# Two conditioned transformer blocks over sixteen batches of 128 tokens

A Trainium2 kernel in raw Bass, and a series of changes to it. Each change is traced through the code, then its result is given.

The kernel runs two transformer blocks on 16 batches of 128 tokens by 128 channels. The first block works on four groups of four batches, and the second block's masked attention with 16 heads works on one batch at a time. In that attention each compute engine runs its own `step(b, u)`, which overlaps the scores of batch b with the front of batch b+1 and the back of batch b-1; the first two and last two steps stand outside a `Fori` whose body holds two. The tensor engine does matmuls and transposes, the scalar engine exponentials and copies out of PSUM, the vector engine maxima, normalisation and statistics, and the Pool engine masks, low parts and residuals. Buffers come in pairs chosen by the parity of the batch, and hand-written semaphore counts order every access between engines.

## The inputs

The reference program's inputs, by name, type and shape:

~~~text
x: float32 [16, 128, 128]
cond_1024: float32 [16, 128]
mask_BxS_bk1: bool [16, 128]
L0_cond_norm1_w: float32 [128]
L0_cond_film1_w: float32 [128, 256]
L0_cond_film1_b: float32 [256]
L0_cond_q_w: float32 [128, 128]
L0_cond_q_b: float32 [128]
L0_cond_k_w: float32 [128, 128]
L0_cond_k_b: float32 [128]
L0_cond_v_w: float32 [128, 128]
L0_cond_v_b: float32 [128]
L0_cond_proj_w: float32 [128, 128]
L0_cond_proj_b: float32 [128]
L0_cond_norm2_w: float32 [128]
L0_cond_film2_w: float32 [128, 256]
L0_cond_film2_b: float32 [256]
L0_cond_mlp_w1: float32 [128, 512]
L0_cond_mlp_b1: float32 [512]
L0_cond_mlp_w2: float32 [512, 128]
L0_cond_mlp_b2: float32 [128]
L1_cond_qkv_w: float32 [384, 128]
L1_cond_qkv_b: float32 [384]
L1_cond_proj_w: float32 [128, 128]
L1_cond_proj_b: float32 [128]
L1_cond_fc1_w: float32 [512, 128]
L1_cond_fc1_b: float32 [512]
L1_cond_fc2_w: float32 [128, 512]
L1_cond_fc2_b: float32 [128]
L1_cond_ada_w: float32 [768, 128]
L1_cond_ada_b: float32 [768]
~~~

## The kernel

This version passes the check below. Parts that the changes do not touch are left out, as marked.

~~~python
from contextlib import ExitStack
import concourse.bass as bass
from concourse import mybir
F32 = mybir.dt.float32
F32R = mybir.dt.float32r
BF16 = mybir.dt.bfloat16
I32 = mybir.dt.int32
ALU = mybir.AluOpType
ACT = mybir.ActivationFunctionType
AX = mybir.AxisListType
B, N, C = 16, 128, 128
H, HD = 16, 8
F = 4 * C
FC = F // C
G = 4
EPS = 1e-6
MASKED = -1e9
ROWS = 32
MROW = 12
_W = [("cond", B), ("film1", 2 * C), ("film2", 2 * C), ("cols0", 16), ("q", C), ("k", C), ("vt", C),
      ("proj", C), ("x_end", 0), ("mlp1", F), ("mlp2", F), ("m_end", 0), ("ada", 6 * C),
      ("cols1", 16), ("qkv", 3 * C), ("proj1", C), ("fc1", F), ("fc2", F)]
# ... lines 23 to 26 left out
W_ALL = _n
_R = [("proj_b", C), ("mlp_b2", C), ("qk_b", 2 * C), ("proj1_b", C), ("fc2_b", C), ("gate_b", 2 * C)]
# ... lines 29 to 32 left out
R_ALL = _n
def build(nc, x, weights, rows, mask, mask_t, gates, out):
    with ExitStack() as ctx:
        def sb(name, shape, dt=F32):
            return ctx.enter_context(nc.sbuf_tensor(name, shape, dt))
        def sem(name):
            return ctx.enter_context(nc.semaphore(name))
        W = sb("W", [128, W_ALL])
        R = sb("R", [128, R_ALL])
# ... lines 42 to 92 left out
        turn_k = [sb(f"turn_k{u}", [N, N], F32R) for u in range(2)]
        sel = [sb(f"sel{u}", [128, 4, N], BF16) for u in range(2)]
        xc = [sb(f"xc{u}", [N, C]) for u in range(2)]
        hc = [sb(f"hc{u}", [C, N]) for u in range(2)]
        qbv = [sb(f"qbv{u}", [N, C]) for u in range(2)]
        qk = [sb(f"qk{u}", [N, 2, H, HD]) for u in range(2)]
        qkx = [sb(f"qkx{u}", [N, 2, H, 4, HD]) for u in range(2)]
        qxT = [sb(f"qxT{u}", [128, 4, N], F32R) for u in range(2)]
        kxT = [sb(f"kxT{u}", [128, 4, N], F32R) for u in range(2)]
        qdiag = [sb(f"qdiag{u}", [128, 4, 4, N], F32R) for u in range(2)]
        kdiag = [sb(f"kdiag{u}", [128, 4, 4, N], F32R) for u in range(2)]
        vx = [sb(f"vx{u}", [N, 8 * 64]) for u in range(2)]
        nmax = [sb(f"nmax{u}", [N, 16]) for u in range(2)]
        mrest = [sb(f"mrest{u}", [N, 16]) for u in range(2)]
        nm = [sb(f"nm{u}", [N, 4, 32], BF16) for u in range(2)]
        nmdiag = [sb(f"nmdiag{u}", [128, 4, N], BF16) for u in range(2)]
        pT = [shared[:, 4 * u:4 * u + 4] for u in range(2)]
        oT = [sb(f"oT{u}", [128, 2, N]) for u in range(2)]
        rden = [sb(f"rden{u}", [N, 16]) for u in range(2)]
        on = [sb(f"on{u}", [N, 16, HD]) for u in range(2)]
        onT = [sb(f"onT{u}", [C, N]) for u in range(2)]
        attn = [sb(f"attn{u}", [N, C]) for u in range(2)]
        ps = ctx.enter_context(nc.psum_tensor("ps", [128, 8, 512], F32))
        def bank(i):
            return ps[:, i, :].rearrange("p (g n) -> p g n", g=G)
        def w(name, size=C, at=0):
            a = W_AT[name] + at
            return W[:, a:a + size]
        def row(name, size=C, at=0):
            a = R_AT[name] + at
            return R[:, a:a + size]
        def col(name, j):
            return w(name, 1, j)
        COL = {"q_b": 0, "k_b": 1, "v_b": 2, "n1": 3, "n2": 4, "film1": 5, "film2": 7, "mlp_b1": 9}
        COL1 = {"ada": 0, "v_b": 6, "fc1": 7}
        names = """settled x_in0 x_in1 x_in2 x_in3 w_film w_attn0 w_ada w_mlp0 w_block1 rows_in mask_in gate_out gate_in y_out
            ident_ok half_ok stats_ok film_mm film_one film_ok silu_e silu_one silu_ok
            ada_mm ada_ok gate_mm gate_ok bias_mm wvp_mm wvp_ok bias_ok bcol_ok pbias_ok
            valid_ok mod32_ok selc_ok mterm_ok selbase_ok upto_ok maskb_ok diag_ok c_first c_keep c_turn c_vinit
            a_pow a_xn a_xb a_T a_h a_Q a_K a_V a_qT a_kT a_v a_S a_max a_exp a_PT a_pT a_PV a_rden a_res
            b_pow b_xn b_xb b_T b_h b_M1 b_gelu b_M2 b_res
            c_pow c_xb c_gp c_nv c_sel c_qbv c_xc c_Tx c_h c_QK c_V c_q c_k c_v c_hiq c_hik c_lo c_Tq c_Tk c_qT c_kT c_qd c_kd
            c_S c_max c_nm c_NT c_nmT c_ST c_exp c_PV c_oT c_T2 c_rden c_on c_T3 c_onT c_pr c_at c_res c_st
            d_pow d_xn d_xb d_T d_h d_M1 d_gelu d_M2 d_gm d_gp d_res""".split()
        s = {n: sem(n) for n in names}
        PER_GROUP = 2 * G + 2
        def stats_end(k, g):
            return PER_GROUP * (G * k + g + 1)
        def settled(eng):
            eng.sem_inc(s["settled"], 1)
        def batch(t, b):
            return t[:, bass.ds(b, 1), :].rearrange("p a c -> p (a c)")
        block = ctx.enter_context(nc.Block())
        @block.sync
        def _(sp):
# ... lines 148 to 163 left out
        def _(pe):
            mm = nc.tensor.matmul
            def transposes(dst, src, signal):
                for j in range(G):
                    ins = nc.tensor.transpose(dst[:, j], src[:, j], ident[:])
                ins.then_inc(signal, 1)
            def a_norm(g):
                pe.wait_ge(s["a_xn"], g + 1)
                transposes(bank(0), xn[g % 2], s["a_T"])
            def a_qkv(g):
                u = g % 2
                pe.wait_ge(s["a_h"], g + 1)
                mm(ps[:, 1, :], w("q"), hT[u][:], start=True, stop=True).then_inc(s["a_Q"], 1)
                mm(ps[:, 2, :], w("k"), hT[u][:], start=True, stop=True).then_inc(s["a_K"], 1)
                pe.wait_ge(s["wvp_ok"], 1)
                for j in range(G):
                    ins = mm(bank(3)[:, j], hT[u][:, j], wvp[:], start=True, stop=True, skip_group_check=True)
                ins.then_inc(s["a_V"], 1)
            def a_scores(g):
                u = g % 2
                pe.wait_ge(s["a_qT"], g + 1)
                pe.wait_ge(s["a_kT"], g + 1)
                for j in range(G):
                    ins = mm(bank(4 + 3 * u)[:, j], qT[u][:, j], kT[u][:, j], start=True, stop=True, skip_group_check=True)
                ins.then_inc(s["a_S"], 1)
                pe.wait_ge(s["a_v"], g + 1)
            def a_turn(g):
                pe.wait_ge(s["a_exp"], G * (g + 1))
                transposes(bank(5), p0[g % 2], s["a_PT"])
            def a_weighted(g):
                pe.wait_ge(s["a_pT"], g + 1)
                if g:
                    pe.wait_ge(s["a_res"], G * g)
                for j in range(G):
                    ins = mm(bank(6)[:, j], pT0[g % 2][:, j], v0[g % 2][:, j], start=True, stop=True, skip_group_check=True)
                ins.then_inc(s["a_PV"], 1)
            def m_norm(p, g, t_bank):
                pe.wait_ge(s[p + "xn"], g + 1)
                if g:
                    pe.wait_ge(s[p + "h"], g)
                transposes(bank(t_bank), xn[g % 2], s[p + "T"])
            def m_up(p, g, w1, h_bank, chunks=range(FC)):
                for f in chunks:
                    if f == 0:
                        pe.wait_ge(s[p + "h"], g + 1)
                    if g:
                        pe.wait_ge(s[p + "gelu"], FC * (g - 1) + f + 1)
                    mm(ps[:, h_bank + f, :], w(w1, C, C * f), hT[g % 2][:], start=True, stop=True).then_inc(s[p + "M1"], 1)
            def m_down(p, g, w2, o_bank):
                pe.wait_ge(s[p + "gelu"], FC * (g + 1))
                if g:
                    pe.wait_ge(s["b_res" if p == "b_" else "d_gm"], g)
                for j in range(G):
                    for f in range(FC):
                        ins = mm(bank(o_bank)[:, j], hid[g % 2][:, f, j], w(w2, C, C * f),
                                 start=(f == 0), stop=(f == FC - 1), skip_group_check=True)
                ins.then_inc(s[p + "M2"], 1)
            def front_a(b, u):
                pe.wait_ge(s["c_xc"], b + 1)
                nc.tensor.transpose(ps[:, 6, 0:N], xc[u][:], ident[:]).then_inc(s["c_Tx"], 1)
            def front_b(b, u):
                pe.wait_ge(s["c_h"], b + 1)
                mm(ps[:, 4, 0:2 * C], hc[u][:], w("qkv", 2 * C), start=True, stop=True).then_inc(s["c_QK"], 1)
                mm(ps[:, 7, 0:C], hc[u][:], w("qkv", C, 2 * C), start=True, stop=True).then_inc(s["c_V"], 1)
            def split_rows(u, n, t):
                return qkx[u][:, n].rearrange("n (t r) s d -> n t (r s d)", t=4)[:, t]
            def front_q(b, u):
                pe.wait_ge(s["c_lo"], 2 * b + 1)
                for t in range(4):
                    ins = nc.tensor.transpose(bank(6)[:, t], split_rows(u, 0, t), ident[:])
                ins.then_inc(s["c_Tq"], 1)
            def front_k(b, u):
                pe.wait_ge(s["c_lo"], 2 * b + 2)
                pe.wait_ge(s["c_turn"], b + 1)
                pe.wait_ge(s["c_v"], b + 1)
                for t in range(4):
                    ins = mm(bank(7)[:, t], split_rows(u, 1, t).bitcast(F32R), turn_k[u][:], start=True, stop=True,
                             skip_group_check=True)
                ins.then_inc(s["c_Tk"], 1)
            def scores(b, u, back):
                pe.wait_ge(s["c_qT"], b + 1)
                pe.wait_ge(s["c_kd"], b + 1)
                for t in range(4):
                    if back and t % 2 == 0:
                        pe.wait_ge(s["c_exp"], 2 * b + t // 2 - 1)
                    ins = mm(ps[:, t, :], qxT[u][:, t], kdiag[u][:, t], start=True, stop=True)
                    if t % 2:
                        ins.then_inc(s["c_S"], 1)
            def scores_t(b, u):
                pe.wait_ge(s["c_kT"], b + 1)
                pe.wait_ge(s["c_qd"], b + 1)
                for t in range(4):
                    if t % 2 == 0:
                        pe.wait_ge(s["c_max"], 2 * b + t // 2 + 1)
                    mm(ps[:, t, :], kxT[u][:, t], qdiag[u][:, t], start=True, stop=False, skip_group_check=True)
            def turn_maxima(b, u, front):
                if front:
                    pe.wait_ge(s["c_k"], b + 2)
                pe.wait_ge(s["c_nm"], 4 * b + 4)
                nc.tensor.transpose(ps[:, 4, 256:256 + N // 2].bitcast(BF16), nm[u][:].rearrange("n r k -> n (r k)"),
                                    identb[:]).then_inc(s["c_NT"], 1)
            def subtract_maxima(b, u):
                pe.wait_ge(s["c_nmT"], b + 1)
                pe.wait_ge(s["c_sel"], b + 1)
                for t in range(4):
                    ins = mm(ps[:, t, :], sel[u][:, t], nmdiag[u][:], start=False, stop=True, skip_group_check=True)
                    if t % 2:
                        ins.then_inc(s["c_ST"], 1)
            def weighted(b, u, e):
                pe.wait_ge(s["c_exp"], 2 * b + e + 1)
                if e == 0:
                    pe.wait_ge(s["c_v"], b + 1)
                    if not isinstance(b, int) or b:
                        pe.wait_ge(s["c_at"], b)
                    else:
                        pe.wait_ge(s["b_res"], 4)
                v = vx[u][:].rearrange("n (e j s c) -> n e j s c", e=2, j=4, s=2)
                p = pT[u].rearrange("n (e t) (k s) q -> n e (t k) s q", e=2, k=2)
                for s2 in range(2):
                    for j in range(4):
                        ins = mm(ps[32 * j:32 * j + 32, 5, N * e:N * e + N], v[:, e, j, s2], p[:, e, j, s2],
                                 start=(s2 == 0), stop=(s2 == 1), skip_group_check=True)
                ins.then_inc(s["c_PV"], 1)
            def back_a(b, u):
                pe.wait_ge(s["c_oT"], b + 1)
                for e in range(2):
                    ins = nc.tensor.transpose(ps[:, 5, 128 * e:128 * e + 128], oT[u][:, e], ident[:])
                ins.then_inc(s["c_T2"], 1)
            def back_b(b, u):
                pe.wait_ge(s["c_on"], b + 1)
                nc.tensor.transpose(ps[:, 4, 0:N], on[u][:].rearrange("n h d -> n (h d)"), ident[:]).then_inc(s["c_T3"], 1)
            def back_c(b, u):
                pe.wait_ge(s["c_onT"], b + 1)
                mm(ps[:, 5, 0:C], onT[u][:], w("proj1"), start=True, stop=True).then_inc(s["c_pr"], 1)
            def step(b, u, back=True, front=True, ahead=True):
                scores(b, u, back)
                if front:
                    front_b(b + 1, 1 - u)
                if back:
                    weighted(b - 1, 1 - u, 0)
                    weighted(b - 1, 1 - u, 1)
                scores_t(b, u)
                if back:
                    back_a(b - 1, 1 - u)
                if front:
                    front_q(b + 1, 1 - u)
                turn_maxima(b, u, front)
                subtract_maxima(b, u)
                if back:
                    back_b(b - 1, 1 - u)
                if front:
                    front_k(b + 1, 1 - u)
                if ahead:
                    pe.wait_ge(s["c_qT"], b + 2)
                    front_a(b + 2, u)
                if back:
                    back_c(b - 1, 1 - u)
# ... lines 321 to 327 left out
            pe.wait_ge(s["w_attn0"], 16)
            mm(ps[:, 6, 0:C], w("vt"), w("proj"), start=True, stop=True).then_inc(s["wvp_mm"], 1)
            pe.wait_ge(s["bcol_ok"], 1)
            mm(ps[:, 5, 0:C], bcol[:], w("proj"), start=True, stop=True).then_inc(s["wvp_mm"], 1)
            a_qkv(0)
            a_norm(1)
# ... lines 334 to 353 left out
            for n, j in enumerate((1, 4, 0, 3)):
                ins = mm(ps[:, 6, B * n:B * n + B], w("ada", C, C * j), silu[:], start=(n == 0), stop=True,
                         skip_group_check=True)
            pe.wait_ge(s["upto_ok"], 2)
            pe.wait_ge(s["valid_ok"], 1)
            ins = mm(ps[:, 6, 4 * B:5 * B], upto[:], valid[:], start=False, stop=True, skip_group_check=True)
            ins.then_inc(s["ada_mm"], 1)
            for n, j in enumerate((2, 5)):
                ins = mm(ps[0:B, 7, C * n:C * n + C], silu[:], w("ada", C, C * j), start=(n == 0), stop=True,
                         skip_group_check=True)
            ins.then_inc(s["gate_mm"], 1)
            m_up("b_", 1, "mlp1", 1)
            pe.wait_ge(s["ada_ok"], 1)
            pe.wait_ge(s["w_block1"], 16)
            pe.wait_ge(s["bcol_ok"], 2)
            mm(ps[:, 6, 0:C], bcol1[:], w("proj1"), start=True, stop=True).then_inc(s["bias_mm"], 1)
            m_norm("b_", 2, 0)
            m_down("b_", 0, "mlp2", 5)
# ... lines 372 to 374 left out
            m_up("b_", 3, "mlp1", 1)
            m_down("b_", 2, "mlp2", 5)
            pe.wait_ge(s["pbias_ok"], 1)
            pe.wait_ge(s["gate_ok"], 1)
            front_a(0, 0)
            pe.wait_ge(s["b_gelu"], 4 * FC)
            front_b(0, 0)
            m_down("b_", 3, "mlp2", 5)
            front_q(0, 0)
            front_k(0, 0)
            pe.wait_ge(s["c_qT"], 1)
            front_a(1, 1)
            pe.wait_ge(s["c_vinit"], 10)
            step(0, 0, back=False)
            step(1, 1)
            with pe.Fori(0, B // 2 - 2) as i:
                step(2 * i + 2, 0)
                step(2 * i + 3, 1)
            step(B - 2, 0, ahead=False)
            step(B - 1, 1, front=False, ahead=False)
            m_norm("d_", 0, 6)
            weighted(B - 1, 1, 0)
            weighted(B - 1, 1, 1)
            m_norm("d_", 1, 6)
            back_a(B - 1, 1)
# ... lines 400 to 413 left out
        def _(act):
            a = nc.scalar.activation
            act.dma_start(W[:, 0:W_AT["q"]], weights[:, 0:W_AT["q"]]).then_inc(s["w_film"], 16)
            act.dma_start(R[:, :], rows.partition_broadcast(128)).then_inc(s["rows_in"], 16)
            act.dma_start(mask_i[:], mask.rearrange("b n -> (b n)").partition_broadcast(128)).then_inc(s["mask_in"], 16)
            act.dma_start(maskt_i[:], mask_t).then_inc(s["mask_in"], 16)
            act.wait_ge(s["w_film"], 16)
            a(cond_e[:], w("cond", B), ACT.Exp, scale=-1.0).then_inc(s["silu_e"], 1)
            def affine(p, g, k, src):
                act.wait_ge(s[p + "T"], g + 1)
                for j in range(G):
                    b = G * g + j
                    ins = a(hT[g % 2][:, j], src[:, j], ACT.Identity, bias=shift[:, k, b:b + 1],
                            scale=scale[:, k, b:b + 1])
                ins.then_inc(s[p + "h"], 1)
            def a_kv(g):
                act.wait_ge(s["a_K"], g + 1)
                a(kT[g % 2][:], bank(2), ACT.Identity, bias=col("cols0", COL["k_b"])).then_inc(s["a_kT"], 1)
                act.wait_ge(s["a_V"], g + 1)
                a(v0[g % 2][:], bank(3), ACT.Copy).then_inc(s["a_v"], 1)
            def a_exp(g):
                u = g % 2
                act.wait_ge(s["a_max"], g + 1)
                for j in range(G):
                    a(p0[u][:, j], bank(4 + 3 * u)[:, j], ACT.Exp, bias=amax[:, u, j:j + 1],
                      accum_out=aden[:, u, j:j + 1]).then_inc(s["a_exp"], 1)
            act.wait_ge(s["film_ok"], 2)
            affine("a_", 0, 0, bank(0))
            act.wait_ge(s["wvp_mm"], 1)
            a(wvp[:], ps[:, 6, 0:C], ACT.Copy).then_inc(s["wvp_ok"], 1)
            a_kv(0)
# ... lines 445 to 451 left out
            def gelus(p, g, func, bcols, bat, h_bank):
                for f in range(FC):
                    act.wait_ge(s[p + "M1"], FC * g + f + 1)
                    if g > 1:
                        act.wait_ge(s[p + "M2"], g - 1)
                    a(hid[g % 2][:, f], bank(h_bank + f), func, bias=col(bcols, bat + f)).then_inc(s[p + "gelu"], 1)
            affine("b_", 0, 1, bank(0))
# ... lines 459 to 465 left out
            def front_h(b, u):
                act.wait_ge(s["c_Tx"], b + 1)
                act.wait_ge(s["ada_ok"], 1)
                a(hc[u][:], ps[:, 6, 0:N], ACT.Identity, bias=shift[:, 2, bass.ds(b, 1)],
                  scale=scale[:, 2, bass.ds(b, 1)]).then_inc(s["c_h"], 1)
            def front_v(b, u):
                act.wait_ge(s["c_V"], b + 1)
                v = ps[:, 7, 0:C].rearrange("n (a k d) -> n a k d", k=2, d=HD)
                slots = vx[u][:].rearrange("n (a z) -> n a z", z=64)
                for k in range(2):
                    ins = a(slots[:, :, 48 * k:48 * k + HD], v[:, :, k], ACT.Copy)
                ins.then_inc(s["c_v"], 1)
            def front_hi(b, u):
                for n, (ready, slots, signal) in enumerate((("c_q", slice(0, 2), "c_hiq"), ("c_k", slice(0, 4, 2), "c_hik"))):
                    act.wait_ge(s[ready], b + 1)
                    a(qkx[u][:, n, :, slots].bitcast(F32R), qk[u][:, n].unsqueeze(2).broadcast_to((N, H, 2, HD)),
                      ACT.Copy).then_inc(s[signal], 1)
            def front_q(b, u):
                act.wait_ge(s["c_Tq"], b + 1)
                a(qxT[u][:], bank(6), ACT.Copy).then_inc(s["c_qT"], 1)
            def front_qdiag(b, u):
                act.wait_ge(s["c_qT"], b + 1)
                for r in range(4):
                    rows = slice(32 * r, 32 * r + 32)
                    ins = a(qdiag[u][rows, :, r], qxT[u][rows], ACT.Copy)
                ins.then_inc(s["c_qd"], 1)
            def weights_of(b, u):
                for e in range(2):
                    act.wait_ge(s["c_ST"], 2 * b + e + 1)
                    a(pT[u][:, 2 * e:2 * e + 2], ps[:, 2 * e:2 * e + 2, :].rearrange("n r (t q) -> n r t q", t=4),
                      ACT.Exp, scale=HD ** -0.5).then_inc(s["c_exp"], 1)
            def back_o(b, u):
                act.wait_ge(s["c_PV"], 2 * b + 2)
                a(oT[u][:], ps[:, 5, 0:2 * N].rearrange("p (e n) -> p e n", e=2), ACT.Copy).then_inc(s["c_oT"], 1)
            def step(b, u, back=True, front=True, ahead=True):
                if front:
                    front_hi(b + 1, 1 - u)
                if back:
                    back_o(b - 1, 1 - u)
                if front:
                    front_v(b + 1, 1 - u)
                    front_q(b + 1, 1 - u)
                weights_of(b, u)
                if front:
                    front_qdiag(b + 1, 1 - u)
                if ahead:
                    front_h(b + 2, u)
            front_h(0, 0)
            act.wait_ge(s["c_vinit"], 6)
            front_v(0, 0)
            front_hi(0, 0)
            front_q(0, 0)
            act.wait_ge(s["diag_ok"], 4)
            front_qdiag(0, 0)
            front_h(1, 1)
            step(0, 0, back=False)
            step(1, 1)
            with act.Fori(0, B // 2 - 2) as i:
                step(2 * i + 2, 0)
                step(2 * i + 3, 1)
            step(B - 2, 0, ahead=False)
            step(B - 1, 1, front=False, ahead=False)
            affine("d_", 0, 3, bank(6))
            back_o(B - 1, 1)
# ... lines 530 to 537 left out
        def _(dve):
# ... lines 539 to 560 left out
            def m_norm(p, k, g):
                dve.wait_ge(s[p + "pow"], g + 1)
                if g > 1:
                    dve.wait_ge(s[p + "T"], g - 1)
                for j in range(G):
                    b = G * g + j
                    if k == 1:
                        ins = v.tensor_scalar(xn[g % 2][:, j], xs[:, b], rstd[:, 1, b:b + 1], None, ALU.mult)
                    else:
                        ins = v.tensor_scalar(xn[g % 2][:, j], xs[:, b], mean[:, 1, b:b + 1], rstd[:, 3, b:b + 1],
                                              ALU.subtract, ALU.mult)
                ins.then_inc(s[p + "xn"], 1)
# ... lines 573 to 589 left out
            def a_q(g):
                dve.wait_ge(s["a_Q"], g + 1)
                v.tensor_scalar(qT[g % 2][:], bank(1), col("cols0", COL["q_b"]), C ** -0.5, ALU.add, ALU.mult)\
                    .then_inc(s["a_qT"], 1)
            def a_max(g):
                u = g % 2
                dve.wait_ge(s["a_S"], g + 1)
                v.tensor_reduce(amax[:, u, :], bank(4 + 3 * u), AX.X, ALU.max, negate=True).then_inc(s["a_max"], 1)
            def a_turn(g):
                dve.wait_ge(s["a_PT"], g + 1)
                v.tensor_copy(pT0[g % 2][:], bank(5)).then_inc(s["a_pT"], 1)
            def a_residual(g):
                u = g % 2
                dve.wait_ge(s["a_exp"], G * (g + 1))
                v.reciprocal(arden[:, u, :], aden[:, u, :]).then_inc(s["a_rden"], 1)
                dve.wait_ge(s["a_rden"], g + 1)
                dve.wait_ge(s["a_xb"], g + 1)
                dve.wait_ge(s["a_PV"], g + 1)
                for j in range(G):
                    b = G * g + j
                    v.scalar_tensor_tensor(out=xs[:, b], in0=bank(6)[:, j], scalar=arden[:, u, j:j + 1], in1=xb[:, b],
                                           op0=ALU.mult, op1=ALU.add).then_inc(s["a_res"], 1)
# ... lines 612 to 639 left out
            def b_residual(g):
                b = G * g
                dve.wait_ge(s["b_M2"], g + 1)
                dve.wait_ge(s["b_xb"], g + 1)
                v.tensor_tensor(xs[:, b:b + G], bank(5), xb[:, b:b + G], ALU.add).then_inc(s["b_res"], 1)
                dve.wait_ge(s["b_res"], g + 1)
                statistics(2, g)
            def d_residual(g):
                b = G * g
                dve.wait_ge(s["d_M2"], g + 1)
                if g > 1:
                    dve.wait_ge(s["d_res"], g - 1)
                v.tensor_tensor(gmul[g % 2][:], bank(7), gate[:, b:b + G, 1, :], ALU.mult).then_inc(s["d_gm"], 1)
                dve.wait_ge(s["d_gm"], g + 1)
                dve.wait_ge(s["d_xb"], g + 1)
                v.tensor_tensor(xs[:, b:b + G], gmul[g % 2][:], xb[:, b:b + G], ALU.add).then_inc(s["d_res"], 1)
# ... lines 656 to 686 left out
            def front_x(b, u):
                if not isinstance(b, int) or b >= 2:
                    dve.wait_ge(s["c_Tx"], b - 1)
                settled(dve)
                v.tensor_scalar(xc[u][:], batch(xs, b), mean[:, 0, bass.ds(b, 1)], rstd[:, 2, bass.ds(b, 1)],
                                ALU.subtract, ALU.mult).then_inc(s["c_xc"], 1)
            def front_qk(b, u):
                dve.wait_ge(s["c_QK"], b + 1)
                dve.wait_ge(s["c_qbv"], b + 1)
                settled(dve)
                v.scalar_tensor_tensor(out=qk[u][:, 0].rearrange("n h d -> n (h d)"), in0=ps[:, 4, 0:C],
                                       scalar=valid[:, bass.ds(b, 1)], in1=qbv[u][:], op0=ALU.mult, op1=ALU.add)\
                    .then_inc(s["c_q"], 1)
                v.tensor_tensor(qk[u][:, 1].rearrange("n h d -> n (h d)"), ps[:, 4, C:2 * C], row("qk_b", C, C), ALU.add)\
                    .then_inc(s["c_k"], 1)
            def front_k(b, u):
                dve.wait_ge(s["c_Tk"], b + 1)
                v.tensor_copy(kxT[u][:], bank(7)).then_inc(s["c_kT"], 1)
                dve.wait_ge(s["c_kT"], b + 1)
                for r in range(4):
                    rows = slice(32 * r, 32 * r + 32)
                    ins = v.tensor_copy(kdiag[u][rows, :, r], kxT[u][rows])
                ins.then_inc(s["c_kd"], 1)
            def maxima(b, u, e):
                dve.wait_ge(s["c_S"], 2 * b + e + 1)
                v.tensor_reduce(nmax[u][:, 8 * e:8 * e + 8],
                                ps[:, 2 * e:2 * e + 2, :].rearrange("n t (r k) -> n (t r) k", r=4), AX.X, ALU.max,
                                negate=True).then_inc(s["c_max"], 1)
            def split_max(b, u):
                m = nmax[u][:].rearrange("n (t r) -> n r t", r=4)
                rest = mrest[u][:].rearrange("n (t r) -> n r t", r=4)
                dve.wait_ge(s["c_max"], 2 * b + 2)
                settled(dve)
                v.tensor_scalar(nm[u][:, :, 0:4], m, valid[:, bass.ds(b, 1)], None, ALU.mult).then_inc(s["c_nm"], 1)
                dve.wait_ge(s["c_nm"], 4 * b + 1)
                settled(dve)
                v.scalar_tensor_tensor(out=rest, in0=m, scalar=valid[:, bass.ds(b, 1)], in1=nm[u][:, :, 0:4],
                                       op0=ALU.mult, op1=ALU.subtract).then_inc(s["c_nm"], 1)
                dve.wait_ge(s["c_nm"], 4 * b + 2)
                v.tensor_copy(nm[u][:, :, 4:8], rest).then_inc(s["c_nm"], 1)
                dve.wait_ge(s["c_nm"], 4 * b + 3)
                v.tensor_tensor(nm[u][:, :, 8:12], rest, nm[u][:, :, 4:8], ALU.subtract).then_inc(s["c_nm"], 1)
            def turned_max(b, u):
                dve.wait_ge(s["c_NT"], b + 1)
                for r in range(4):
                    rows = slice(32 * r, 32 * r + 32)
                    ins = v.tensor_copy(nmdiag[u][rows, r], ps[rows, 4, 256:256 + N // 2].bitcast(BF16))
                ins.then_inc(s["c_nmT"], 1)
            def normalise(b, u):
                o = ps[:, 5, 0:256].rearrange("n (h z) -> n h z", z=16)
                dve.wait_ge(s["c_T2"], b + 1)
                v.reciprocal(rden[u][:], o[:, :, HD]).then_inc(s["c_rden"], 1)
                dve.wait_ge(s["c_rden"], b + 1)
                v.tensor_tensor(on[u][:], o[:, :, 0:HD], rden[u][:].unsqueeze(2).broadcast_to((N, 16, HD)), ALU.mult)\
                    .then_inc(s["c_on"], 1)
            def turned_o(b, u):
                dve.wait_ge(s["c_T3"], b + 1)
                v.tensor_copy(onT[u][:], ps[:, 4, 0:N]).then_inc(s["c_onT"], 1)
            def gated(b, u):
                dve.wait_ge(s["c_pr"], b + 1)
                dve.wait_ge(s["gate_in"], 16)
                settled(dve)
                v.tensor_tensor(attn[u][:], ps[:, 5, 0:C], gate[:, bass.ds(b, 1), 0, :].rearrange("p a c -> p (a c)"),
                                ALU.mult).then_inc(s["c_at"], 1)
            def next_statistics(b):
                dve.wait_ge(s["c_res"], b + 1)
                settled(dve)
                v.bn_stats(bn_c[:], batch(xs, b)).then_inc(s["c_st"], 1)
                dve.wait_ge(s["c_st"], 4 * b + 1)
                settled(dve)
                v.bn_aggr(agg_c[:], bn_c[:]).then_inc(s["c_st"], 1)
                dve.wait_ge(s["c_st"], 4 * b + 2)
                settled(dve)
                v.tensor_copy(mean[:, 1, bass.ds(b, 1)], agg_c[:, 0:1]).then_inc(s["c_st"], 1)
                v.tensor_scalar(var_eps[:, 3, bass.ds(b, 1)], agg_c[:, 1:2], EPS, None, ALU.add).then_inc(s["c_st"], 1)
            def step(b, u, back=True, front=True, ahead=True, stats=True):
                maxima(b, u, 0)
                if front:
                    front_qk(b + 1, 1 - u)
                maxima(b, u, 1)
                split_max(b, u)
                turned_max(b, u)
                if back:
                    normalise(b - 1, 1 - u)
                if ahead:
                    front_x(b + 2, u)
                if back:
                    turned_o(b - 1, 1 - u)
                if front:
                    front_k(b + 1, 1 - u)
                if back:
                    gated(b - 1, 1 - u)
                if stats:
                    next_statistics(b - 2)
# ... lines 781 to 783 left out
            b_residual(3)
            dve.wait_ge(s["diag_ok"], 4)
            front_k(0, 0)
            front_x(1, 1)
# ... lines 788 to 809 left out
        def _(pool):
# ... lines 811 to 821 left out
            def root(k, g, signal):
                if k < 3:
                    pool.wait_ge(s["stats_ok"], stats_end(k, g))
                else:
                    pool.wait_ge(s["c_st"], 4 * G * (g + 1))
                pool.wait_ge(s["half_ok"], 1)
                p.tensor_tensor(rstd[:, k, G * g:G * g + G], var_eps[:, k, G * g:G * g + G], half[:, 0:G], ALU.pow)\
                    .then_inc(signal, 1)
            def bias_add(g, bias, signal):
                b = G * g
                p.tensor_tensor(xb[:, b:b + G], xs[:, b:b + G], bias.unsqueeze(1).broadcast_to((N, G, C)), ALU.add)\
                    .then_inc(signal, 1)
            def a_norm(g):
                root(0, g, s["a_pow"])
                pool.wait_ge(s["a_pow"], g + 1)
                if g > 1:
                    pool.wait_ge(s["a_T"], g - 1)
                for j in range(G):
                    b = G * g + j
                    ins = p.tensor_scalar(xn[g % 2][:, j], xs[:, b], rstd[:, 0, b:b + 1], 0.0, ALU.mult, ALU.add)
                ins.then_inc(s["a_xn"], 1)
# ... lines 843 to 854 left out
            root(1, 0, s["b_pow"])
            pool.wait_ge(s["w_ada"], 16)
            p.tensor_scalar(bcol1[:], ident[:], 0.0, col("cols1", COL1["v_b"]), ALU.mult, ALU.add).then_inc(s["bcol_ok"], 1)
            root(1, 1, s["b_pow"])
            root(1, 2, s["b_pow"])
            root(1, 3, s["b_pow"])
            for g in range(4):
                pool.wait_ge(s["a_res"], G * (g + 1))
                bias_add(g, row("mlp_b2"), s["b_xb"])
            for u in range(2):
                p.memset(vx[u][:], 0.0).then_inc(s["c_vinit"], 1)
                p.memset(nm[u][:], 0.0).then_inc(s["c_vinit"], 1)
                p.memset(nmdiag[u][:], 0.0).then_inc(s["c_vinit"], 1)
            pool.wait_ge(s["c_vinit"], 6)
            for u in range(2):
                for k in range(2):
                    z = vx[u][:].rearrange("n (a z) -> n a z", z=64)[:, :, 48 * k + HD:48 * k + HD + 1]
                    p.memset(z, 1.0).then_inc(s["c_vinit"], 1)
            for m in qdiag + kdiag:
                p.memset(m[:].bitcast(F32), 0.0).then_inc(s["diag_ok"], 1)
            pool.wait_ge(s["mask_in"], 32)
            p.tensor_scalar(mask_b[:].rearrange("p b n -> p (b n)"), mask_i[:].rearrange("p b n -> p (b n)"), 1.0, 0.0,
                            ALU.mult, ALU.add).then_inc(s["maskb_ok"], 1)
            pool.wait_ge(s["selc_ok"], 1)
            p.tensor_scalar(mask_term[:].rearrange("p b n -> p (b n)"), mask_i[:].rearrange("p b n -> p (b n)"),
                            row_amp[:, 0:1], row_neg[:, 0:1], ALU.mult, ALU.add).then_inc(s["mterm_ok"], 1)
            root(2, 0, s["c_pow"])
            p.tensor_copy(sel_base[:], sel_f[:].unsqueeze(2).broadcast_to((128, 4, N))).then_inc(s["selbase_ok"], 1)
            def prepare(b, u):
                settled(pool)
                p.tensor_tensor(qbv[u][:], row("qk_b"), valid[:, bass.ds(b, 1)].broadcast_to((N, C)), ALU.mult)\
                    .then_inc(s["c_qbv"], 1)
                one = first[:, bass.ds(b, 1)].broadcast_to((N, N))
                p.tensor_tensor(nofirst[u][:], ident[:], one, ALU.subtract).then_inc(s["c_first"], 1)
                p.tensor_tensor(gtmp[:, u], gate[:, bass.ds(b, 1), 0, :].rearrange("p a c -> p (a c)"), pbias1[:], ALU.mult)\
                    .then_inc(s["c_gp"], 1)
                pool.wait_ge(s["c_first"], b + 1)
                settled(pool)
                p.tensor_tensor(keep[u][:], nofirst[u][:], mask_b[:, bass.ds(b, 1), :].rearrange("p a n -> p (a n)"),
                                ALU.mult).then_inc(s["c_keep"], 1)
                pool.wait_ge(s["c_gp"], b + 1)
                settled(pool)
                p.tensor_tensor(batch(xb, b), batch(xs, b), gtmp[:, u], ALU.add).then_inc(s["c_xb"], 1)
                pool.wait_ge(s["c_keep"], b + 1)
                settled(pool)
                p.tensor_tensor(turn_k[u][:], keep[u][:], one, ALU.add).then_inc(s["c_turn"], 1)
                if not isinstance(b, int) or b >= 2:
                    pool.wait_ge(s["c_ST"], 2 * b - 2)
                    settled(pool)
                p.tensor_tensor(sel[u][:], sel_base[:], mask_term[:, bass.ds(b, 1), :].broadcast_to((128, 4, N)), ALU.add)\
                    .then_inc(s["c_sel"], 1)
                p.tensor_copy(nm[u][:, :, MROW], valid[:, bass.ds(b, 1)].broadcast_to((N, 4))).then_inc(s["c_nv"], 1)
            def lower(b, u):
                for n, (hi, lo, signal) in enumerate(((slice(0, 2), slice(2, 4), "c_hiq"),
                                                      (slice(0, 4, 2), slice(1, 4, 2), "c_hik"))):
                    pool.wait_ge(s[signal], b + 1)
                    p.tensor_tensor(qkx[u][:, n, :, lo].bitcast(F32R), qk[u][:, n].unsqueeze(2).broadcast_to((N, H, 2, HD)),
                                    qkx[u][:, n, :, hi], ALU.subtract).then_inc(s["c_lo"], 1)
            def residual(b, u):
                pool.wait_ge(s["c_at"], b + 1)
                pool.wait_ge(s["c_xb"], b + 1)
                settled(pool)
                p.tensor_tensor(batch(xs, b), attn[u][:], batch(xb, b), ALU.add).then_inc(s["c_res"], 1)
            def step(b, u, back=True, front=True, ahead=True):
                if front:
                    lower(b + 1, 1 - u)
                if ahead:
                    prepare(b + 2, u)
                if back:
                    residual(b - 1, 1 - u)
            pool.wait_ge(s["mterm_ok"], 1)
            pool.wait_ge(s["selbase_ok"], 1)
            pool.wait_ge(s["gate_in"], 16)
            pool.wait_ge(s["pbias_ok"], 1)
            pool.wait_ge(s["valid_ok"], 1)
            pool.wait_ge(s["c_vinit"], 10)
            pool.wait_ge(s["maskb_ok"], 1)
            prepare(0, 0)
            root(2, 1, s["c_pow"])
            prepare(1, 1)
            lower(0, 0)
            root(2, 2, s["c_pow"])
            root(2, 3, s["c_pow"])
            step(0, 0, back=False)
            step(1, 1)
            with pool.Fori(0, B // 2 - 2) as i:
                step(2 * i + 2, 0)
                step(2 * i + 3, 1)
            step(B - 2, 0, ahead=False)
            def d_bias(g):
                b = G * g
                p.tensor_tensor(gtmp[:], gate[:, b:b + G, 1, :], row("fc2_b").unsqueeze(1).broadcast_to((N, G, C)),
                                ALU.mult).then_inc(s["d_gp"], 1)
                pool.wait_ge(s["d_gp"], g + 1)
                p.tensor_tensor(xb[:, b:b + G], xs[:, b:b + G], gtmp[:], ALU.add).then_inc(s["d_xb"], 1)
                pool.wait_ge(s["d_xb"], g + 1)
            root(3, 0, s["d_pow"])
            root(3, 1, s["d_pow"])
            root(3, 2, s["d_pow"])
            step(B - 1, 1, front=False, ahead=False)
            residual(B - 1, 1)
            pool.wait_ge(s["c_res"], B)
            d_bias(0)
            root(3, 3, s["d_pow"])
            for g in range(1, 4):
                d_bias(g)
def kernel(**inputs):
# ... lines 962 to 967 left out
    def columns(*vectors):
        cols = np.concatenate([v.reshape(-1, 128) for v in vectors]).T
        return np.concatenate([cols, np.zeros((128, 16 - cols.shape[1]), np.float32)], axis=1)
    packed = {
        "cond": a["cond_1024"].T, "film1": l0["film1_w"], "film2": l0["film2_w"],
# ... lines 973 to 992 left out
    aps = [nc.dram_tensor(n, v.shape, mybir.dt.from_np(v.dtype), kind="ExternalInput").ap() for n, v in in_map.items()]
    gates = nc.dram_tensor("gates", (B, 2 * C), F32, kind="Internal").ap()
    out = nc.dram_tensor("out", (N, B, C), F32, kind="ExternalOutput").ap()
# ... lines 996 to 999 left out
~~~

## The check

Each version is built for the chip and then run in the instruction-level simulator with its race detector on. The run must end, and the outputs must be finite and agree with the reference within bounds. A version can fail by a data race (a PSUM bank conflict among them), a semaphore race, a deadlock, NaN or inf, wrong values, a read of memory that it has not written, or a refusal by the build. The simulator fills memory that was never written with NaN and refuses most reads of bytes that still belong to an earlier tile.

## Change 1, to the kernel above

~~~diff
--- before.py
+++ after.py
@@ -105,7 +105,7 @@
         nmax = [sb(f"nmax{u}", [N, 16]) for u in range(2)]
         mrest = [sb(f"mrest{u}", [N, 16]) for u in range(2)]
         nm = [sb(f"nm{u}", [N, 4, 32], BF16) for u in range(2)]
-        nmdiag = [sb(f"nmdiag{u}", [128, 4, N], BF16) for u in range(2)]
+        nmT = [sb(f"nmT{u}", [128, N], BF16) for u in range(2)]
         pT = [shared[:, 4 * u:4 * u + 4] for u in range(2)]
         oT = [sb(f"oT{u}", [128, 2, N]) for u in range(2)]
         rden = [sb(f"rden{u}", [N, 16]) for u in range(2)]
@@ -240,6 +240,8 @@
                     ins = mm(bank(7)[:, t], split_rows(u, 1, t).bitcast(F32R), turn_k[u][:], start=True, stop=True,
                              skip_group_check=True)
                 ins.then_inc(s["c_Tk"], 1)
+            def rows_of(r):
+                return slice(32 * r, 32 * r + 32)
             def scores(b, u, back):
                 pe.wait_ge(s["c_qT"], b + 1)
                 pe.wait_ge(s["c_kd"], b + 1)
@@ -266,7 +268,9 @@
                 pe.wait_ge(s["c_nmT"], b + 1)
                 pe.wait_ge(s["c_sel"], b + 1)
                 for t in range(4):
-                    ins = mm(ps[:, t, :], sel[u][:, t], nmdiag[u][:], start=False, stop=True, skip_group_check=True)
+                    for r in range(4):
+                        ins = mm(bank(t)[:, r], sel[u][rows_of(r), t], nmT[u][rows_of(r), :], start=False, stop=True,
+                                 skip_group_check=True)
                     if t % 2:
                         ins.then_inc(s["c_ST"], 1)
             def weighted(b, u, e):
@@ -384,7 +388,7 @@
             front_k(0, 0)
             pe.wait_ge(s["c_qT"], 1)
             front_a(1, 1)
-            pe.wait_ge(s["c_vinit"], 10)
+            pe.wait_ge(s["c_vinit"], 8)
             step(0, 0, back=False)
             step(1, 1)
             with pe.Fori(0, B // 2 - 2) as i:
@@ -499,11 +503,11 @@
                 a(oT[u][:], ps[:, 5, 0:2 * N].rearrange("p (e n) -> p e n", e=2), ACT.Copy).then_inc(s["c_oT"], 1)
             def step(b, u, back=True, front=True, ahead=True):
                 if front:
+                    front_v(b + 1, 1 - u)
                     front_hi(b + 1, 1 - u)
                 if back:
                     back_o(b - 1, 1 - u)
                 if front:
-                    front_v(b + 1, 1 - u)
                     front_q(b + 1, 1 - u)
                 weights_of(b, u)
                 if front:
@@ -511,7 +515,7 @@
                 if ahead:
                     front_h(b + 2, u)
             front_h(0, 0)
-            act.wait_ge(s["c_vinit"], 6)
+            act.wait_ge(s["c_vinit"], 4)
             front_v(0, 0)
             front_hi(0, 0)
             front_q(0, 0)
@@ -728,10 +732,7 @@
                 v.tensor_tensor(nm[u][:, :, 8:12], rest, nm[u][:, :, 4:8], ALU.subtract).then_inc(s["c_nm"], 1)
             def turned_max(b, u):
                 dve.wait_ge(s["c_NT"], b + 1)
-                for r in range(4):
-                    rows = slice(32 * r, 32 * r + 32)
-                    ins = v.tensor_copy(nmdiag[u][rows, r], ps[rows, 4, 256:256 + N // 2].bitcast(BF16))
-                ins.then_inc(s["c_nmT"], 1)
+                v.tensor_copy(nmT[u][:], ps[:, 4, 256:256 + N // 2].bitcast(BF16)).then_inc(s["c_nmT"], 1)
             def normalise(b, u):
                 o = ps[:, 5, 0:256].rearrange("n (h z) -> n h z", z=16)
                 dve.wait_ge(s["c_T2"], b + 1)
@@ -864,8 +865,7 @@
             for u in range(2):
                 p.memset(vx[u][:], 0.0).then_inc(s["c_vinit"], 1)
                 p.memset(nm[u][:], 0.0).then_inc(s["c_vinit"], 1)
-                p.memset(nmdiag[u][:], 0.0).then_inc(s["c_vinit"], 1)
-            pool.wait_ge(s["c_vinit"], 6)
+            pool.wait_ge(s["c_vinit"], 4)
             for u in range(2):
                 for k in range(2):
                     z = vx[u][:].rearrange("n (a z) -> n a z", z=64)[:, :, 48 * k + HD:48 * k + HD + 1]
@@ -927,7 +927,7 @@
             pool.wait_ge(s["gate_in"], 16)
             pool.wait_ge(s["pbias_ok"], 1)
             pool.wait_ge(s["valid_ok"], 1)
-            pool.wait_ge(s["c_vinit"], 10)
+            pool.wait_ge(s["c_vinit"], 8)
             pool.wait_ge(s["maskb_ok"], 1)
             prepare(0, 0)
             root(2, 1, s["c_pow"])
~~~

The change replaces the block-diagonal `nmdiag` with a plain `nmT`, splits each product of `subtract_maxima` into four 32-row matmuls, lowers the `c_vinit` counts, and moves `front_v` ahead of `front_hi` and `back_o`. Two things are to be checked: whether the four matmuls add to each bank what the one did, and whether `weighted(b - 1, 1 - u)` finishes reading `vx[1 - u]` before `front_v(b + 1, 1 - u)` writes it.

`sel[u][rows_of(r), t]` and `nmT[u][rows_of(r), :]` lie on partitions 32r to 32r+31, and product r goes to `bank(t)[:, r]`. `nmdiag` was zero off its diagonal blocks, so column block r also received only those 32 rows: the sums agree. But the stationary operands now start at partitions 0, 32, 64 and 96, four row tiles, and each writes all 128 partitions of bank t. No wait stands inside the `for r` loop. The Trainium skill's PSUM page says that different row tiles must not write one bank and quadrant at the same time, and that software must order them. In `subtract_maxima(0, 0)` the products for r = 0 and r = 1 collide in bank 0.

`front_b(b + 1, 1 - u)` raises `c_V` before `weighted(b - 1, 1 - u, 0)` is issued. `front_v` waits only for that `c_V`, and `back_o`, which waits for `c_PV`, now follows it. So `front_v(2, 0)` may write `vx[0]` under `weighted(0, 0)`. That second fault needs `step(1, 1)`, so the bank collision of step 0 is met first.

Verdict: it fails with a data race.

Result: the version failed with a data race.

~~~text
PsumBankConflict: PSUM bank conflict (core 0): PE WRITE(ps) and the earlier PE WRITE(ps) both use PSUM bank 0, partitions 0-31, and nothing orders them: the earlier instruction is PE instruction #226 and engine PE is only synchronized with PE instructions through #225. PSUM collision: two Tensor Engine matmuls from different row tiles (stationary operands at SBUF partitions 0 and 32, tiling mode 32x128) write the same PSUM bank quadrant (partitions 0-127 and 0-127) without ordering. The PE array runs different row tiles of one tiling mode concurrently; on trn2 this is NRT error 1004 (PSUM_COLLISION) at 4 or more fp32 columns per matmul and silently wrong sums at 1-2 columns. Order the two with a semaphore wait, or put them on different banks. (neuron-cc's scheduler fences such pairs, in a pass concourse does not run; Tile serializes the accesses to each PSUM bank.)
[cut]
~~~

## Change 2, to the kernel above

~~~diff
--- before.py
+++ after.py
@@ -278,7 +278,7 @@
                     else:
                         pe.wait_ge(s["b_res"], 4)
                 v = vx[u][:].rearrange("n (e j s c) -> n e j s c", e=2, j=4, s=2)
-                p = pT[u].rearrange("n (e t) (k s) q -> n e (t k) s q", e=2, k=2)
+                p = pT[u][:].rearrange("n (e t) (k s) q -> n e (t k) s q", e=2, k=2)
                 for s2 in range(2):
                     for j in range(4):
                         ins = mm(ps[32 * j:32 * j + 32, 5, N * e:N * e + N], v[:, e, j, s2], p[:, e, j, s2],
@@ -384,7 +384,7 @@
             front_k(0, 0)
             pe.wait_ge(s["c_qT"], 1)
             front_a(1, 1)
-            pe.wait_ge(s["c_vinit"], 10)
+            pe.wait_ge(s["c_vinit"], 8)
             step(0, 0, back=False)
             step(1, 1)
             with pe.Fori(0, B // 2 - 2) as i:
~~~

The change indexes `pT[u]` with `[:]` before the rearrange in `weighted` and lowers the tensor engine's `c_vinit` wait from 10 to 8. Two things are to be checked: whether `pT[u][:]` names the same elements of `shared` as `pT[u]`, and whether the last two `c_vinit` memsets, which write ones into `vx[1]`, are ordered before the first `weighted` that reads `vx[1]`.

`pT` holds `shared[:, 4 * u:4 * u + 4]`, already a view with four entries on its second axis. `[:]` takes the whole first axis, the partitions, and leaves the later axes alone. The rearrange then splits the same four entries as `(e t)`, the elements that `weights_of` fills through `pT[u][:, 2 * e:2 * e + 2]`. The matmul operand is the same.

The Pool engine raises `c_vinit` six times for zeroing and four times for ones, first twice for `vx[0]` and then twice for `vx[1]`: ten in all. A wait for 8 leaves out the two for `vx[1]`. Above that line, however, the tensor engine has passed `front_k(0, 0)`, which holds `pe.wait_ge(s["c_turn"], b + 1)`, a wait for 1. `c_turn` is raised in `prepare`, and the Pool engine calls `prepare(0, 0)` only after `pool.wait_ge(s["c_vinit"], 10)`. So `c_turn` at 1 means that all ten memsets are complete. The first read of `vx[1]` is `weighted(1, 1, 0)` in `step(2, 0)`, behind that wait.

Verdict: it passes the check.

Result: the version passed the check.

## Change 3, to the kernel above

~~~diff
--- before.py
+++ after.py
@@ -511,7 +511,7 @@
                 if ahead:
                     front_h(b + 2, u)
             front_h(0, 0)
-            act.wait_ge(s["c_vinit"], 6)
+            act.wait_ge(s["c_vinit"], 4)
             front_v(0, 0)
             front_hi(0, 0)
             front_q(0, 0)
~~~

The change lowers the scalar engine's `c_vinit` wait ahead of the first `front_v` from 6 to 4, leaving the memsets and their order as they were. Two things are to be checked: whether a `c_vinit` count of 4 covers the zeroing of both `vx[0]` and `vx[1]`, and whether nothing the scalar engine does afterwards relies on the memsets of `nm[1]` and `nmdiag[1]`.

The zeroing loop raises `c_vinit` in the order `vx[0]` 1, `nm[0]` 2, `nmdiag[0]` 3, `vx[1]` 4, `nm[1]` 5, `nmdiag[1]` 6. The Trainium skill's GPSIMD page says that an instruction completes only when all eight cores are done, and its TensorE page that each core's queue is strictly first in, first out. A count of 4 therefore means that both `vx` buffers are zeroed. The later memsets of ones touch column `48 * k + HD` of each slot, while `front_v` writes the eight columns before it, so those need no order.

The scalar engine's attention functions write `hc`, `vx`, `qkx`, `qxT`, `qdiag`, `pT` and `oT`, never `nm` or `nmdiag`. The vector engine writes those two in `split_max` and `turned_max`, behind its own `dve.wait_ge(s["diag_ok"], 4)`; the Pool engine raises `diag_ok` after waiting for `c_vinit` at 6. The tensor engine reads both inside `step`, behind its wait for 10. For `qdiag` the scalar engine keeps its separate wait on `diag_ok`. The two dropped counts ordered nothing else.

Verdict: it passes the check.

Result: the version passed the check.

## Change 4, to the kernel above

~~~diff
--- before.py
+++ after.py
@@ -384,7 +384,7 @@
             front_k(0, 0)
             pe.wait_ge(s["c_qT"], 1)
             front_a(1, 1)
-            pe.wait_ge(s["c_vinit"], 10)
+            pe.wait_ge(s["c_vinit"], 8)
             step(0, 0, back=False)
             step(1, 1)
             with pe.Fori(0, B // 2 - 2) as i:
@@ -499,6 +499,7 @@
                 a(oT[u][:], ps[:, 5, 0:2 * N].rearrange("p (e n) -> p e n", e=2), ACT.Copy).then_inc(s["c_oT"], 1)
             def step(b, u, back=True, front=True, ahead=True):
                 if front:
+                    front_v(b + 1, 1 - u)
                     front_hi(b + 1, 1 - u)
                 if back:
                     back_o(b - 1, 1 - u)
~~~

The change adds a call of `front_v(b + 1, 1 - u)` at the head of the scalar engine's `step`, keeps the later call, and lowers the tensor engine's `c_vinit` wait to 8. Two things are to be checked: whether a `c_v` count of `b + 1` still means that `front_v` is done for batch `b`, and whether `weighted(b - 1, 1 - u)` finishes reading `vx[1 - u]` before the added call writes it.

`front_v(0, 0)` brings `c_v` to 1 and the two calls in step 0 bring it to 3. `front_k(1, 1)` waits for 2, so it may write bank 7 under the second call's read, and `front_k(2, 0)` waits for 3, reached before `front_v(2, 0)` runs: the count has lost its meaning. In `step(1, 1)` the added `front_v(2, 0)` waits only for `c_V`, raised ahead of `weighted(0, 0, 0)`, and precedes `back_o`, so `vx[0]` is unprotected.

A third place comes earlier. In `step(0, 0, back=False)` both `front_v(1, 1)` calls write the same columns of `vx[1]`, with only `front_hi(1, 1)` between. Its `c_q` and `c_k` lead back through `c_QK` and `c_h` to `front_h(1, 1)`, before the first call. The second call's `c_V` wait is already met, and no wait between the two calls depends on the first call's `c_v`. The Trainium skill's VectorE page reports a ScalarE accumulator result read stale by the next operation without a semaphore. The writes are a race, met before `front_k(1, 1)`, which still needs `lower(1, 1)`. This pair copies equal values, so it alone would not harm a chip.

Verdict: it fails with a data race.

Result: the version failed with a data race.

~~~text
RaceCondition: Single-core race (core 0)
WRITE(vx1) without proper synchronization with prior op WRITE(vx1) which is Activation instruction #90, but this WRITE is only synchronized with Activation instructions through #89.
Prior Instruction I-1105 : ACT Activation wait:S[c_V]>=2 out=[dt.float32@vx1_set:[[512, 128], [64, 8], [1, 8]]] in=[dt.float32@ps_set+3584:[[4096, 128], [16, 8], [1, 8]], 0, 1, 0] func=ActivationFunctionType.Copy 
Current Instruction I-1112 : ACT Activation wait:S[c_V]>=2 out=[dt.float32@vx1_set:[[512, 128], [64, 8], [1, 8]]] in=[dt.float32@ps_set+3584:[[4096, 128], [16, 8], [1, 8]], 0, 1, 0] func=ActivationFunctionType.Copy 
~~~

## Change 5, to the kernel above

~~~diff
--- before.py
+++ after.py
@@ -112,6 +112,7 @@
         on = [sb(f"on{u}", [N, 16, HD]) for u in range(2)]
         onT = [sb(f"onT{u}", [C, N]) for u in range(2)]
         attn = [sb(f"attn{u}", [N, C]) for u in range(2)]
+        gated = [sb(f"gated{u}", [N, C]) for u in range(2)]
         ps = ctx.enter_context(nc.psum_tensor("ps", [128, 8, 512], F32))
         def bank(i):
             return ps[:, i, :].rearrange("p (g n) -> p g n", g=G)
@@ -132,7 +133,7 @@
             a_pow a_xn a_xb a_T a_h a_Q a_K a_V a_qT a_kT a_v a_S a_max a_exp a_PT a_pT a_PV a_rden a_res
             b_pow b_xn b_xb b_T b_h b_M1 b_gelu b_M2 b_res
             c_pow c_xb c_gp c_nv c_sel c_qbv c_xc c_Tx c_h c_QK c_V c_q c_k c_v c_hiq c_hik c_lo c_Tq c_Tk c_qT c_kT c_qd c_kd
-            c_S c_max c_nm c_NT c_nmT c_ST c_exp c_PV c_oT c_T2 c_rden c_on c_T3 c_onT c_pr c_at c_res c_st
+            c_S c_max c_nm c_NT c_nmT c_ST c_exp c_PV c_oT c_T2 c_rden c_on c_T3 c_onT c_pr c_at c_ga c_res c_st
             d_pow d_xn d_xb d_T d_h d_M1 d_gelu d_M2 d_gm d_gp d_res""".split()
         s = {n: sem(n) for n in names}
         PER_GROUP = 2 * G + 2
@@ -224,6 +225,8 @@
             def front_b(b, u):
                 pe.wait_ge(s["c_h"], b + 1)
                 mm(ps[:, 4, 0:2 * C], hc[u][:], w("qkv", 2 * C), start=True, stop=True).then_inc(s["c_QK"], 1)
+                if not isinstance(b, int) or b:
+                    pe.wait_ge(s["c_kT"], b)
                 mm(ps[:, 7, 0:C], hc[u][:], w("qkv", C, 2 * C), start=True, stop=True).then_inc(s["c_V"], 1)
             def split_rows(u, n, t):
                 return qkx[u][:, n].rearrange("n (t r) s d -> n t (r s d)", t=4)[:, t]
~~~

The change allocates two `gated` buffers, adds a semaphore `c_ga`, and makes the tensor engine's `front_b` wait for `c_kT` to reach `b` before the matmul into bank 7. Two things are to be checked: whether the added allocations fit and leave the vector engine's function `gated` in effect, and whether `c_kT` can reach `b` without any work that this `front_b` has yet to issue.

Each `gated{u}` is `[N, C]` in fp32, 512 bytes per partition, so the pair adds 1 KiB to a partition with about 208 KiB usable; the tensors whose sizes are printed take about 89 KiB of it, and the rest stand in lines left out. `names` grows from 126 to 127 entries, against the 256 on the core, of which some are reserved. No printed line uses `c_ga` or the two buffers. Inside the vector engine's block, `def gated(b, u)` binds a name local to that block, so `gated(b - 1, 1 - u)` in its `step` still calls the function.

`front_b(0, 0)` has the integer 0 and gets no new wait. Every other call is `front_b(b + 1, 1 - u)` in `step(b, u)`, which waits for `c_kT` at b+1. It follows `scores(b, u, back)`, whose two opening waits include `pe.wait_ge(s["c_kd"], b + 1)`. The vector engine's `front_k(b, u)` raises `c_kT`, waits for it at b+1, and only then makes the copies that raise `c_kd`. So the new condition is already true when it is tested. The `c_Tk` behind it comes from the tensor engine's `front_k(b, u)`, issued in the previous step or, for batch 0, in the prologue. No circle can form.

Verdict: it passes the check.

Result: the version passed the check.
